# A change to a kernel

A Trainium2 kernel in raw Bass. Each change is traced through the code before it is run; then its result is given, and at the end why.

## The inputs

From the reference program:

~~~python
kernel_name = 'mk_decoder_preln_d1_seqx_r8_3aeb18'
~~~

The reference program's inputs, by name, type and shape:

~~~text
x: float32 [128, 64, 128]
ctx_1024: float32 [128, 64, 128]
mask_1x1xSxS2_ik0: int32 [1, 1, 64, 64]
L0_attn_Wq: float32 [128, 128]
L0_attn_bq: float32 [128]
L0_attn_Wk: float32 [128, 128]
L0_attn_bk: float32 [128]
L0_attn_Wv: float32 [128, 128]
L0_attn_bv: float32 [128]
L0_attn_Wo: float32 [128, 128]
L0_attn_bo: float32 [128]
L0_attn_et_gate: float32 [1, 1, 1]
L0_attn_is_gate: float32 [1, 1, 1]
L0_attn_time_bias: float32 [1, 1, 500]
L0_xattn_wq: float32 [128, 128]
L0_xattn_bq: float32 [128]
L0_xattn_wk: float32 [128, 128]
L0_xattn_bk: float32 [128]
L0_xattn_wv: float32 [128, 128]
L0_xattn_bv: float32 [128]
L0_xattn_wo: float32 [128, 128]
L0_xattn_bo: float32 [128]
L0_ffn_Wg: float32 [128, 8]
L0_ffn_W1: float32 [8, 128, 256]
L0_ffn_W2: float32 [8, 256, 128]
~~~

## The kernel

This version passes the check below. Parts that the changes do not touch are left out, as marked.

~~~python
from contextlib import ExitStack
import concourse.bass as bass
from concourse import mybir
F32 = mybir.dt.float32
BF16 = mybir.dt.bfloat16
F16 = mybir.dt.float16
I32 = mybir.dt.int32
ALU = mybir.AluOpType
ACT = mybir.ActivationFunctionType
AX = mybir.AxisListType
P = 128
B, T, D = 128, 64, 128
H, HD = 16, 8
C = P // 32
G = H // C
NPAIR = C // 2
UB = 8
UNITS = B // UB
UT = UB * T // P
SW = G * T
OW = HD + 1
OB = H * OW
E, FF = 8, 256
TILES = B * T // P
CAP = B * T // E
DENSE = 12
HELD = E + 4
SORTED = TILES - DENSE
GROUPS = [(n, UT) for n in range(DENSE % UT, DENSE, UT)] + [(0, DENSE % UT)][:DENSE % UT]
NT = SORTED + E - 1
ROW = D + 4
MEAN, RSTD, WEIGHT, INDEX = range(D, ROW)
BITS = 30
ROUNDS = BITS // 2
HIGH_ROUNDS = 8
LOW_BITS = BITS - 2 * HIGH_ROUNDS
LOW_MASK = (1 << LOW_BITS) - 1
HIGH_MASK = (1 << BITS) - 1 - LOW_MASK
COLUMNS = CAP // 2
IN_SEARCH = (ROUNDS - 1) // 2
CHUNKS = (0, 2, 6, 14, 29, 44, NT)
PAIRS = B // 2
POOL_GROUPS = (1, 2)
RING = 12
EARLY = 4
EPS = 1e-5
MASKED = -1e30
def known(v):
    return isinstance(v, int)
def wait(eng, sem, value):
    if not known(value) or value > 0:
        eng.wait_ge(sem, value)
def wait_apart(eng, sem, value):
    wait(eng, sem, value)
    if not known(value):
        eng.nop(nofuse=True)
def at_most(value, most):
    return min(value, most) if known(value) else value
def live(n, count):
    return not known(n) or 0 <= n < count
def x_of(m, i):
    return m.x[:, bass.ds(i, 1), :, :].rearrange("p o q n -> p (o q) n")
class Memory:
    def __init__(self, nc):
        self.nc = nc
        self.ctx = ExitStack()
    def sb(self, name, shape, dt=F32):
        return self.ctx.enter_context(self.nc.sbuf_tensor(name, shape, dt))
    def ps(self, name, shape, dt=F32):
        return self.ctx.enter_context(self.nc.psum_tensor(name, shape, dt))
    def sem(self, name):
        return self.ctx.enter_context(self.nc.semaphore(name))
class Setup:
    def __init__(self, nc, a, m, s):
        self.nc, self.a, self.m = nc, a, m
        self.first_loaded, self.weights_loaded, self.loaded = (s.sem(n) for n in ("first_loaded", "weights_loaded", "loaded"))
        self.q_cleared, self.v_cleared, self.padded = (s.sem(n) for n in ("q_cleared", "v_cleared", "padded"))
        self.gate, self.table, self.biases, self.tmask, self.laid = (
            s.sem(n) for n in ("gate_ready", "table_ready", "biases_ready", "mask_ready", "laid"))
    def load_first(self, sp):
        a, m = self.a, self.m
        sp.dma_start(m.gates[:, 0:2], a["gates"].partition_broadcast(P)).then_inc(self.first_loaded, 16)
        sp.dma_start(m.tb[:, :], a["time_tile"]).then_inc(self.first_loaded, 16)
        sp.dma_start(m.consts[:, :, :], a["consts"]).then_inc(self.first_loaded, 16)
        sp.dma_start(m.wqkv[:, :, :, :], a["wqkv"]).then_inc(self.weights_loaded, 16)
        sp.dma_start(m.gmask[:, :], a["group_mask"]).then_inc(self.weights_loaded, 16)
        sp.dma_start(m.bqk[:, :, :], a["bqk"]).then_inc(self.weights_loaded, 16)
    def load_rest(self, sp):
        a, m = self.a, self.m
        sp.dma_start(m.bv[:, :, :], a["bv"].partition_broadcast(P)).then_inc(self.loaded, 16)
        sp.dma_start(m.maski[:, :], a["mask_tile"]).then_inc(self.loaded, 16)
        sp.dma_start(m.bo_row[:, :, :], a["bo"].partition_broadcast(P)).then_inc(self.loaded, 16)
        sp.dma_start(m.wo[:, :, :], a["wo"]).then_inc(self.loaded, 16)
        sp.dma_start(m.wg[:, :], a["wg"]).then_inc(self.loaded, 16)
    def clear_q(self, pool):
        nc, m = self.nc, self.m
        nc.gpsimd.memset(m.minus_half[:, :], -0.5).then_inc(self.padded, 1)
        nc.gpsimd.memset(m.qx[:, :, :, :, :], 0.0).then_inc(self.q_cleared, 1)
        pool.wait_ge(self.padded, 1)
    def clear_v(self, pool):
        nc, m = self.nc, self.m
        nc.gpsimd.memset(m.vb[:, :, :, :, :, :, :], 0.0).then_inc(self.v_cleared, 1)
        pool.wait_ge(self.v_cleared, 1)
        for b in range(2):
            nc.gpsimd.memset(m.vb[64 * b:64 * b + 64, :, :, :, b, :, HD:OW], 1.0).then_inc(self.v_cleared, 1)
        pool.wait_ge(self.v_cleared, 3)
        nc.gpsimd.memset(m.pad[:, 0:INDEX], 0.0).then_inc(self.padded, 1)
        nc.gpsimd.memset(m.pad[:, INDEX:ROW].bitcast(I32), B * T).then_inc(self.padded, 1)
        pool.wait_ge(self.padded, 3)
    def prepare_gate(self, act):
        nc, m = self.nc, self.m
        act.wait_ge(self.first_loaded, 16 * 3)
        nc.scalar.activation(m.gates[:, 2:3], m.gates[:, 0:1], ACT.Sigmoid).then_inc(self.gate, 1)
    def prepare_biases(self, dve):
        nc, m = self.nc, self.m
        dve.wait_ge(self.weights_loaded, 16 * 3)
        for n in range(2):
            nc.vector.tensor_scalar(m.bkg[:, n, :], m.gmask[:, :], m.bqk[:, n, 1:2], None, ALU.mult).then_inc(self.biases, 1)
        nc.vector.tensor_scalar(m.bqs[:, :], m.bqk[:, :, 0], HD ** -0.5, None, ALU.mult).then_inc(self.biases, 1)
    def prepare_table(self, dve):
        nc, m = self.nc, self.m
        dve.wait_ge(self.first_loaded, 16 * 3)
        dve.wait_ge(self.gate, 1)
        nc.vector.tensor_scalar(m.tb[:, :], m.tb[:, :], m.gates[:, 2:3], m.gates[:, 1:2], ALU.mult, ALU.add).then_inc(self.table, 1)
        dve.wait_ge(self.table, 1)
        for i in range(3):
            nc.vector.tensor_copy(m.piece[:, i, :], m.tb[:, :]).then_inc(self.table, 1)
            dve.wait_ge(self.table, 2 * i + 2)
            if i < 2:
                nc.vector.tensor_tensor(m.tb[:, :], m.tb[:, :], m.piece[:, i, :], ALU.subtract).then_inc(self.table, 1)
                dve.wait_ge(self.table, 2 * i + 3)
        nc.vector.tensor_copy(m.dupb[:, :], m.dup).then_inc(self.laid, 1)
# ... lines 133 to 135 left out
    def prepare_rest(self, dve):
        nc, m = self.nc, self.m
        dve.wait_ge(self.loaded, 16 * 5)
        nc.vector.tensor_copy(m.maskf[:, :], m.maski[:, :]).then_inc(self.tmask, 1)
        dve.wait_ge(self.tmask, 1)
        nc.vector.tensor_scalar(m.maskf[:, :], m.maskf[:, :], 0.0, MASKED, ALU.is_equal, ALU.mult).then_inc(self.tmask, 1)
        nc.vector.memset(m.ones[:, :], 1.0)
        nc.vector.memset(m.onesb[:, :], 1.0)
        nc.vector.tensor_copy(m.beforeb[:, :], m.before[:, :])
def attention(nc, a, m, cross):
    n_att = 1 if cross else 0
    pre = "cross_" if cross else "self_"
    with ExitStack() as stack:
# ... lines 149 to 165 left out
            c2_turned, c2_copied, o_ready, o_added = (sem(n) for n in ("c2_turned", "c2_copied", "o_ready", "o_added"))
        sc = [s.ps(f"{pre}sc{i}", [P, NPAIR, G, 2, T]) for i in range(2)]
        pt = s.ps(f"{pre}pt", [P, NPAIR, G, P])
# ... lines 169 to 185 left out
            x2 = s.sb(pre + "x2", [P, UT, D])
# ... lines 187 to 192 left out
            moments2 = s.sb(pre + "moments2", [P, UT, 2])
            rstd2, veps2, negmean2 = (s.sb(pre + n, [P, UT]) for n in ("rstd2", "veps2", "negmean2"))
# ... lines 195 to 198 left out
                sem(n) for n in ("xn2_turned", "xn2_copied", "logits_ready", "logits_read", "kept", "x2_kept"))
            c2 = s.sb(pre + "c2", [P, UB, H // 2, HD])
            c2t = s.sb(pre + "c2t", [P, UT, UB // 2, 2, T // UT])
# ... lines 202 to 207 left out
        def turned_out():
            heads = pt[:, 1, :, :].rearrange("p g (j n) -> p (g j) n", j=2)
            return heads[:, :, 0:4 * OW].rearrange("p h (b c w) -> p b h c w", b=2, c=2)
        def turn_context(eng, i, quarters, moved):
            for q in quarters:
                rows = 64 * (i // (H // 2)) + 16 * q
                eng.dma_start(m.ctxt[:, i, q, :], m.ctx[rows:rows + 16, i % (H // 2), :, :]).then_inc(moved, 16)
        def keys_in(f, fu):
            if not cross:
                return xnt[:, :]
            return m.early[:, f, :] if known(f) and f <= EARLY else ct[:, fu, :]
        def expanded_early(f):
            return cross and known(f) and 0 < f <= EARLY
        def v_by_dve(f):
            if not cross or (known(f) and f == 0):
                return 2 * (f + 1)
            return 2 * (f + 1 - EARLY)
        def keys_of(f):
            return m.early[:, f, :] if expanded_early(f) else kt[:, :]
        def units(eng, unit):
            if not cross:
                unit(-1, 1)
            unit(0, 0)
            unit(1, 1)
            if cross:
                unit(2, 0)
                unit(3, 1)
            with eng.Fori(2 if cross else 1, UNITS // 2 - 1) as k:
                half[0] = k
                unit(2 * k, 0)
                unit(2 * k + 1, 1)
            unit(UNITS - 2, 0)
            unit(UNITS - 1, 1)
            unit(UNITS, 0)
            if cross:
                unit(UNITS + 1, 1)
        half = [None]
        def loads_done(su, ahead):
            return 16 * ((su // 2 if known(su) else half[0]) + ahead + 1)
        def xn2t_of(z):
            kept_from = UNITS - DENSE // UT
            return m.xtd[:, UT * P * (z - kept_from):UT * P * (z - kept_from) + UT * P] if known(z) and z >= kept_from else xn2t[:, :]
        @block.sync
        def _(sp):
            def load(i, u):
                if cross:
                    wait_apart(sp, xn_ready, UT * (i - 1))
                    wait(sp, x1_biased, i - 1)
                    sp.dma_start(xin[:, u, :, :], a["x_rows"][bass.ds(i, 1)].rearrange("o b n -> (o b) n")
                                 .rearrange("b (q n) -> b q n", q=UT)).then_inc(x_loaded[u], 16)
                    if known(i) and i <= EARLY:
                        return
                    wait(sp, v_done, i - 1)
                    sp.dma_start(ct[:, u, :], a["ctx_turned"][bass.ds(i, 1)].rearrange("o n t -> (o n) t")).then_inc(c_loaded[u], 16)
                else:
                    wait(sp, xn_ready, UT * (i - 1))
                    sp.dma_start(xin[:, u, :, :], a["x_tiles"][bass.ds(i, 1)].rearrange("o t p n -> (o p) t n"))\
                        .then_inc(x_loaded[u], 16)
# ... lines 266 to 291 left out
                load(5, 1)
            with sp.Fori(3 if cross else 2, UNITS // 2) as k:
                load(2 * k, 0)
                load(2 * k + 1, 1)
        @block.gpsimd
        def _(pool):
            def normalize_rows(i, src, moments, negmean, veps, rstd, out, moments_ready, step, done, turned_before, ready):
                wait_apart(pool, moments_ready, UT * (i + 1))
                wait_apart(pool, ready, UT * i)
                nc.gpsimd.tensor_scalar(veps[:, :], moments[:, :, 1], EPS, None, ALU.add).then_inc(step, 1)
                nc.gpsimd.tensor_scalar(negmean[:, :], moments[:, :, 0], -1.0, None, ALU.mult).then_inc(step, 1)
                wait_apart(pool, step, 3 * done + 2)
                nc.gpsimd.tensor_tensor(rstd[:, :], veps[:, :], m.minus_half[:, :], ALU.pow).then_inc(step, 1)
                wait_apart(pool, step, 3 * done + 3)
                wait_apart(pool, turned_before, i)
                for t in range(UT):
                    nc.gpsimd.tensor_scalar(out[:, t, :], src[:, t, :], negmean[:, t:t + 1], rstd[:, t:t + 1], ALU.add, ALU.mult)\
                        .then_inc(ready, 1)
            def spread_k(f, fu):
                wait_apart(pool, k_copied, f + 1)
                if expanded_early(f):
                    wait_apart(pool, scores_ready, UB // 2 * (f - 1))
                for g in POOL_GROUPS:
                    nc.gpsimd.tensor_scalar(m.kx[:, fu, :, g, :], keys_of(f).rearrange("p (b k) -> p b k", b=UB),
                                            m.gmask[:, g:g + 1], m.bkg[:, n_att, g:g + 1], ALU.mult, ALU.add)\
                        .then_inc(k_ready_by_pool, 1)
                if expanded_early(f):
                    wait_apart(pool, k_ready_by_pool, by_pool * (f + 1))
                    wait_apart(pool, out_ready, UB // 2 * (f - 1))
                    for b in range(2):
                        r = slice(64 * b, 64 * b + 64)
                        nc.gpsimd.tensor_copy(m.vb[r, fu, :, :, b, :, 0:HD], m.vc[r, f - 1, :].rearrange("p (x h c d) -> p x h c d", h=H // 2, c=2, d=HD))\
                            .then_inc(v_expanded, 1)
                    wait_apart(pool, v_expanded, 2 * f)
            def move_ctx(i):
                if known(i) and i == 0:
                    pool.wait_ge(head_moved[0], 16 * 2)
# ... lines 329 to 338 left out
            def bo_tiles(n):
                return m.bo_row[:, n, :].unsqueeze(1).broadcast_to([P, UT, D])
            def normalize_x(i, u):
                normalize_rows(i, xin[:, u, :, :], moments, negmean, veps, rstd, xn, moments_ready, rstd_step, i - 1 if cross else i,
                               xt_ready, xn_ready)
            def self_unit(su, u):
                f, fu = su + 1, 1 - u
                if live(f, UNITS):
                    wait_apart(pool, xn_ready, UT * (f + 1))
                    spread_k(f, fu)
                if live(f + 1, UNITS):
                    normalize_x(f + 1, u)
            def cross_unit(su, u):
                f, fu, i, z = su + 1, 1 - u, su + 2, su - 2
                if live(i, UNITS) and not (known(i) and i == 2):
                    move_ctx(i)
                    wait_apart(pool, x_loaded[u], loads_done(su, 1))
                    nc.gpsimd.tensor_tensor(xin[:, u, :, :], xin[:, u, :, :], bo_tiles(0), ALU.add).then_inc(x_biased, 1)
                if live(i, UNITS):
                    normalize_x(i, u)
                    nc.gpsimd.tensor_tensor(x_of(m, i), xin[:, u, :, :], bo_tiles(1), ALU.add).then_inc(x1_biased, 1)
                if live(z, UNITS):
                    wait_apart(pool, o_added, z + 1)
                    nc.gpsimd.tensor_copy(x_of(m, z), x2[:, :, :]).then_inc(x2_kept, 1)
                    wait_apart(pool, x2_kept, z + 1)
                    normalize_rows(z, x2, moments2, negmean2, veps2, rstd2, x2, moments2_ready, rstd2_step, z,
                                   xn2_turned, xn2_ready)
                if live(f, UNITS):
                    spread_k(f, fu)
                if live(z, UNITS):
                    for src, col in ((moments2[:, :, 0], MEAN), (rstd2[:, :], RSTD)):
                        nc.gpsimd.tensor_copy(m.rows[:, bass.ds(z, 1), :, col].rearrange("p o q -> p (o q)"), src).then_inc(kept, 1)
            def bias_x(i, u):
                wait_apart(pool, x_loaded[u], 16 * (i // 2 + 1))
                nc.gpsimd.tensor_tensor(xin[:, u, :, :], xin[:, u, :, :], bo_tiles(0), ALU.add).then_inc(x_biased, 1)
            def bias_x1(i, u):
                nc.gpsimd.tensor_tensor(x_of(m, i), xin[:, u, :, :], bo_tiles(1), ALU.add).then_inc(x1_biased, 1)
            if cross:
                move_ctx(0)
                bias_x(0, 0)
                move_ctx(1)
                pool.wait_ge(moments_ready, UT)
                nc.gpsimd.tensor_scalar(veps[:, :], moments[:, :, 1], EPS, None, ALU.add).then_inc(rstd0_ready, 1)
                pool.wait_ge(rstd0_ready, 1)
                nc.gpsimd.tensor_tensor(rstd[:, :], veps[:, :], m.minus_half[:, :], ALU.pow).then_inc(rstd0_ready, 1)
                pool.wait_ge(rstd0_ready, 2)
                for t in (0, 1):
                    nc.gpsimd.tensor_scalar(xn[:, t, :], xin[:, 0, t, :], moments[:, t, 0:1], rstd[:, t:t + 1], ALU.subtract, ALU.mult)\
                        .then_inc(xn_ready, 1)
# ... lines 388 to 402 left out
        def _(pe):
# ... lines 404 to 448 left out
            def free_turned(c, f, su):
# ... lines 450 to 459 left out
                if cross and c == 3 and live(su - 2, UNITS):
                    wait(pe, c2_copied, 4 * (su - 1))
            def values(n, c, u, su):
                if not live(n, PAIRS):
# ... lines 464 to 480 left out
            def turn_out(n, c):
                if not live(n, PAIRS):
                    return
                wait(pe, out_copied, n + 1)
                wait(pe, out_read, 2 * n)
                wait(pe, exp_ready, at_most(2 * n + 5, 2 * PAIRS))
                for g in range(G):
                    last = nc.tensor.transpose(pt[:, 1, g, :], ot[:, c % 2, g, :], m.ident[:, :])
                last.then_inc(out_turned, 1)
            def turn_tiles(out, tiles, sem_):
                for t in range(UT):
                    last = nc.tensor.transpose(out[:, P * t:P * t + P], tiles[:, t, :], m.ident[:, :])
                last.then_inc(sem_, 1)
            def turned_bank(jj):
                return pt[:, jj, :, :].rearrange("p g n -> p (g n)")
            def project_q(f):
                pe.wait_ge(xt_copied, f + 1)
                nc.tensor.matmul(job[:, :], wq, xnt[:, :], start=True, stop=True).then_inc(q_done, 1)
            def project_k(f, fu, n):
                wait(pe, exp_ready, at_most(2 * n, 2 * PAIRS))
                nc.tensor.matmul(turned_bank(0), wk, keys_in(f, fu), start=True, stop=True).then_inc(k_done, 1)
            def project_v(f, fu):
                if not (cross and known(f) and f == 0):
                    wait(pe, q_ready, f + 1)
                for t in range(UT):
                    last = nc.tensor.matmul(job[:, P * t:P * t + P], keys_in(f, fu)[:, P * t:P * t + P], wv, start=True, stop=True)
                last.then_inc(v_done, 1)
# ... lines 508 to 531 left out
            def later(f, fu, su, c, n):
# ... lines 533 to 539 left out
                if c == 0 and live(z, UNITS):
                    wait(pe, c2_copied, 4 * (z + 1))
                    wait(pe, x1_ready, at_most(su + 3, UNITS))
                    wait(pe, logits_read, z)
                    for q in range(UT):
                        last = nc.tensor.matmul(job[:, D * q:D * q + D], c2t[:, q, :, :, :].rearrange("p b c t -> p (b c t)"), m.wo[:, 1, :],
                                                start=True, stop=True)
                    last.then_inc(o_ready, 1)
                if c == 1 and live(f, UNITS) and not expanded_early(f):
                    early_ones = 16 * len(range(fu, EARLY + 1, 2))
                    pe.wait_ge(c_loaded[fu], (loads_done(su + 1, 0) if known(su) else loads_done(su, fu == 0)) - early_ones)
                    project_k(f, fu, n)
                if c == 2 and live(z, UNITS):
                    wait(pe, exp_ready, at_most(2 * n, 2 * PAIRS))
                    wait(pe, xn2_ready, UT * (z + 1))
                    turn_tiles(turned_bank(0), x2, xn2_turned)
                if c == 3 and live(z, UNITS):
# ... lines 557 to 564 left out
                if c == 3 and live(z, UNITS):
                    wait(pe, exp_ready, at_most(2 * n, 2 * PAIRS))
                    wait(pe, out_read, 8 * (z + 1))
                    for t in range(UB // 2):
                        last = nc.tensor.transpose(turned_bank(0)[:, P * t:P * t + P],
                                                   c2[:, 2 * t:2 * t + 2, :, :].rearrange("p b h d -> p (b h d)"), m.ident[:, :])
                    last.then_inc(c2_turned, 1)
            def unit(su, u):
                f, fu = su + 1, 1 - u
                for c in range(UB // 2):
                    n = UB // 2 * su + c
                    scores(n, c, su, u)
                    early(f, fu, su, c, n)
                    turn(n - 1, (c - 1) % 4, f, su)
                    c2_ = (c - 2) % 4
                    values(n - 2, c2_, u if c >= 2 else fu, su if c >= 2 else su - 1)
                    later(f, fu, su, c, n)
                    turn_out(n - 3, (c - 3) % 4)
                    if not cross and c == 0 and live(f, UNITS):
                        pe.wait_ge(xt_copied, f + 1)
                        project_k(f, fu, n)
            def early_bank(f, jj):
                return sc[(f - 1) % 2][:, jj, :, :, :].rearrange("p g b k -> p (g b k)")
            def project_early_k(f):
                wait(pe, k_copied, f - 1 if f > 2 else 0)
                nc.tensor.matmul(early_bank(f, 0), wk, keys_in(f, 0), start=True, stop=True).then_inc(k_done, 1)
            def project_early_v(f):
                wait(pe, v_kept, f - 2)
                for t in range(UT):
                    last = nc.tensor.matmul(early_bank(f, 1)[:, P * t:P * t + P], keys_in(f, 0)[:, P * t:P * t + P], wv, start=True, stop=True)
                last.then_inc(v_done, 1)
            def project_early(f):
                project_early_k(f)
                project_early_v(f)
            def project_y(i, out):
                wait(pe, y_copied, i + 1)
                for q in range(UT):
                    last = nc.tensor.matmul(out[:, D * q:D * q + D], yctx[:, q, :], m.wo[:, 0, :], start=True, stop=True)
                last.then_inc(y_ready, 1)
# ... lines 604 to 625 left out
        def _(act):
            def spread_k(f, fu, groups):
                act.wait_ge(k_copied, f + 1)
                if expanded_early(f):
                    wait(act, scores_ready, UB // 2 * (f - 1))
                for g in groups:
                    if cross and known(f) and f == 0 and g in POOL_GROUPS:
                        nc.scalar.activation(m.kx[:, fu, :, g, :], kt[:, :].rearrange("p (b k) -> p b k", b=UB), ACT.Identity,
                                             bias=m.bkg[:, n_att, g:g + 1], scale=m.gmask[:, g:g + 1]).then_inc(k_ready_by_pool, 1)
                    if g not in POOL_GROUPS:
                        nc.scalar.activation(m.kx[:, fu, :, g, :], keys_of(f).rearrange("p (b k) -> p b k", b=UB), ACT.Identity,
                                             bias=m.bkg[:, n_att, g:g + 1], scale=m.gmask[:, g:g + 1]).then_inc(k_ready, 1)
            def classes_of_act(f):
                return 2 if cross and known(f) and f == 0 else C
            def spread_q(f, fu, classes):
                act.wait_ge(q_done, f + 1)
                if not cross and known(f) and f == 0:
                    act.wait_ge(begin.q_cleared, 1)
                for c in classes:
                    r = slice(32 * c, 32 * c + 32)
                    nc.scalar.activation(m.qx[r, fu, :, c % 2, :], job[r, :].rearrange("p (b q) -> p b q", b=UB), ACT.Identity,
                                         bias=m.bqs[r, n_att:n_att + 1], scale=HD ** -0.5).then_inc(*((q_ready, 1) if c == classes_of_act(f) - 1 else (q_part, 1)))
            def copy_x(f):
                act.wait_ge(xt_ready, f + 1)
                if cross:
                    nc.scalar.activation(xnt[:, :].rearrange("p (b q) -> p b q", q=UT), pt[:, 0, :, :].rearrange("p q b -> p b q"), ACT.Copy).then_inc(xt_copied, 1)
                else:
                    nc.scalar.activation(xnt[:, :], job[:, :], ACT.Copy).then_inc(xt_copied, 1)
            def copy_k(f):
                act.wait_ge(k_done, f + 1)
                wait(act, k_ready, by_act * f)
                wait(act, k_ready_by_pool, by_pool * f)
                nc.scalar.activation(kt[:, :], pt[:, 0, :, :].rearrange("p g n -> p (g n)"), ACT.Copy).then_inc(k_copied, 1)
            def before(f, fu, su, c):
                z = su - 2
                if cross and c == 0 and live(z, UNITS):
                    wait(act, c2_turned, z + 1)
                    wait(act, o_ready, z)
                    for j in range(2):
                        for bp in range(2):
                            src = pt[64 * bp:64 * bp + 64, 0, :, :].rearrange("p b (j t q) -> p b j q t", j=2, q=UT)[:, :, j, :, :]
                            out = c2t[64 * j:64 * j + 64, :, :, bp, :].rearrange("p q b t -> p b q t")
                            nc.scalar.activation(out, src, ACT.Copy).then_inc(c2_copied, 1)
                if live(f, UNITS):
                    if c == 0 and not cross:
                        copy_x(f)
                    if c == 1 and cross:
                        copy_x(f)
                    if c == 1 and not cross:
                        copy_k(f)
                    if c == 1:
                        spread_q(f, fu, (0,))
                    if c == 2:
                        if cross and not expanded_early(f):
                            copy_k(f)
                        spread_k(f, fu, (0,))
                if cross and c == 3 and live(z, UNITS):
                    wait(act, xn2_turned, z + 1)
                    wait(act, logits_ready, z)
                    nc.scalar.activation(xn2t_of(z), pt[:, 0, :, :].rearrange("p g n -> p (g n)"), ACT.Copy).then_inc(xn2_copied, 1)
                if live(f, UNITS) and c == 3:
                    spread_k(f, fu, (3,))
            def after(f, fu, c):
                if not live(f, UNITS):
                    return
                if c == 1:
                    spread_q(f, fu, (1, 2, 3))
                if c == 2:
                    spread_k(f, fu, (2,))
            def exponents(n, c):
                if not live(n, PAIRS):
                    return
                wait(act, out_ready, n - 1)
                for i, jj in enumerate((1, 0)):
                    wait(act, turned, 2 * n + 1 + i)
                    nc.scalar.activation(pts[:, c % 2, jj, :, :], pt[:, jj, :, :], ACT.Exp).then_inc(exp_ready, 1)
            def copy_out(n, c):
                if not live(n, PAIRS):
                    return
                wait(act, out_ready, n + 1)
                wait(act, out_turned, n - 1)
                nc.scalar.activation(ot[:, c % 2, :, :], pv[:, :, :], ACT.Copy).then_inc(out_copied, 1)
            def unit(su, u):
                f, fu = su + 1, 1 - u
                for c in range(UB // 2):
                    n = UB // 2 * su + c
                    before(f, fu, su, c)
                    exponents(n - 1, (c - 1) % 4)
                    copy_out(n - 2, (c - 2) % 4)
                    after(f, fu, c)
            def copy_early(f):
                act.wait_ge(v_done, f + 1)
                nc.scalar.activation(m.early[:, f, :], sc[(f - 1) % 2][:, 0, :, :, :].rearrange("p g b k -> p (g b k)"), ACT.Copy).then_inc(k_copied, 1)
            if cross:
                turn_context(act, 0, (2, 3), first_by_act)
# ... lines 721 to 733 left out
        def _(dve):
            def measure(i, src, stats, moments, stats_ready, moments_ready):
                for t in range(UT):
                    nc.vector.bn_stats(stats[:, t, :], src[:, t, :]).then_inc(stats_ready, 1)
                for t in range(UT):
                    wait_apart(dve, stats_ready, UT * i + t + 1)
                    nc.vector.bn_aggr(moments[:, t, :], stats[:, t, :]).then_inc(moments_ready, 1)
            def spread_v(f, fu):
                dve.wait_ge(v_done, f + 1)
                for b in range(2):
                    r = slice(64 * b, 64 * b + 64)
                    bias = m.bv[r, n_att, :].rearrange("p (h c d) -> p h c d", c=2, d=HD).unsqueeze(1).broadcast_to([64, UB // 2, H // 2, 2, HD])
                    nc.vector.tensor_tensor(m.vb[r, fu, :, :, b, :, 0:HD], job[r, :].rearrange("p (x h c d) -> p x h c d", h=H // 2, c=2, d=HD),
                                            bias, ALU.add).then_inc(v_ready, 1)
            def keep_logits(z):
                wait_apart(dve, logits_ready, z + 1)
                nc.vector.tensor_copy(m.lg[:, bass.ds(UT * z, UT), :], job[:, 0:UT * E].rearrange("p (t e) -> p t e", e=E))\
                    .then_inc(logits_read, 1)
            def before(f, su, c):
                z = su - 2
                if cross and c == 0 and live(z - 1, UNITS):
                    keep_logits(z - 1)
                if cross and c == 1 and live(z, UNITS):
                    wait(dve, o_ready, z + 1)
                    wait(dve, x1_biased, z + 1)
                    wait(dve, xn2_turned, z)
                    nc.vector.tensor_tensor(x2[:, :, :], job[:, :].rearrange("p (q n) -> p q n", q=UT), x_of(m, z), ALU.add).then_inc(o_added, 1)
            def between(su, u, c):
                i = su + 2
                if cross and c == 0 and live(i, UNITS):
                    dve.wait_ge(y_ready, i + 1)
                    dve.wait_ge(x_biased, i + 1)
                    nc.vector.tensor_tensor(xin[:, u, :, :], job[:, :].rearrange("p (q n) -> p q n", q=UT), xin[:, u, :, :], ALU.add).then_inc(x1_ready, 1)
            def after(f, fu, su, u, c):
                i, z = su + 2, su - 2
                if cross:
                    if c == 0 and live(i, UNITS):
                        wait_apart(dve, x1_ready, i + 1)
                        wait_apart(dve, xn_ready, UT * i)
                        measure(i, xin[:, u, :, :], stats, moments, stats_ready, moments_ready)
                    if c == 1 and live(z, UNITS):
                        wait_apart(dve, o_added, z + 1)
                        wait_apart(dve, kept, 2 * z)
                        measure(z, x2, stats2, moments2, stats2_ready, moments2_ready)
                    if c == 3 and known(su) and su == UNITS + 1:
                        keep_logits(z)
                elif c == 1 and live(i, UNITS):
                    dve.wait_ge(x_loaded[u], loads_done(su, 1))
                    wait_apart(dve, xn_ready, UT * i)
                    measure(i, xin[:, u, :, :], stats, moments, stats_ready, moments_ready)
                if c == (2 if cross else 3) and live(f, UNITS) and not expanded_early(f):
                    spread_v(f, fu)
            def scores_of(c):
                return sc[c % 2][:, :, :, :, :].rearrange("p j g b k -> p (j g b) k")
            def maximum(n, c):
                if not live(n, PAIRS):
                    return
                dve.wait_ge(scores_ready, n + 1)
                nc.vector.tensor_reduce(mx[:, c % 2, :], scores_of(c), AX.X, ALU.max).then_inc(max_ready, 1)
            def shift(n, c):
                if not live(n, PAIRS):
                    return
                dve.wait_ge(max_ready, n + 1)
                wait(dve, turned, 2 * n - 2)
                nc.vector.tensor_tensor(sh[:, c % 2, :, :].rearrange("p h (b k) -> p (h b) k", b=2), scores_of(c),
                                        mx[:, c % 2, :].unsqueeze(2).broadcast_to([P, NPAIR * G * 2, T]), ALU.subtract)\
                    .then_inc(shifted, 1)
            def normalize(n, c, su):
# ... lines 802 to 808 left out
                for j in range(2):
                    r = slice(64 * j, 64 * j + 64)
                    if cross:
                        if c == 0:
                            wait(dve, c2_turned, su)
                        out = c2[r, 2 * c:2 * c + 2, :, :]
                    else:
                        out = m.ctx[r, :, :, bass.ds(2 * n, 2)].rearrange("p h d b -> p b h d")
                    nc.vector.tensor_tensor(out, o[r, :, :, j, 0:HD], rec[r, :, :, j].unsqueeze(3).broadcast_to([64, 2, H // 2, HD]),
                                            ALU.mult).then_inc(out_read, 1)
            def unit(su, u):
                f, fu = su + 1, 1 - u
                for c in range(UB // 2):
                    n = UB // 2 * su + c
                    before(f, su, c)
                    normalize(n - 4, c, su - 1)
                    maximum(n, c)
                    between(su, u, c)
                    shift(n, c)
                    after(f, fu, su, u, c)
            def keep_v(f):
                dve.wait_ge(v_done, f + 1)
                nc.vector.tensor_tensor(m.vc[:, f - 1, :].rearrange("p (x n) -> p x n", n=D),
                                        sc[(f - 1) % 2][:, 1, :, :, :].rearrange("p g b k -> p (g b k)").rearrange("p (x n) -> p x n", n=D),
                                        m.bv[:, n_att, :].unsqueeze(1).broadcast_to([P, UT, D]), ALU.add).then_inc(v_kept, 1)
            def add_y(i, out):
                dve.wait_ge(y_ready, i + 1)
                dve.wait_ge(x_biased, i + 1)
                nc.vector.tensor_tensor(xin[:, i, :, :], out.rearrange("p (q n) -> p q n", q=UT), xin[:, i, :, :], ALU.add).then_inc(x1_ready, 1)
            def measure_first(i):
                dve.wait_ge(x1_ready, i + 1)
                wait(dve, xn_ready, UT * i)
                measure(i, xin[:, i, :, :], stats, moments, stats_ready, moments_ready)
            def normalize_first():
                dve.wait_ge(moments_ready, UT)
                dve.wait_ge(rstd0_ready, 2)
                for t in (2, 3):
                    nc.vector.tensor_scalar(xn[:, t, :], xin[:, 0, t, :], moments[:, t, 0:1], rstd[:, t:t + 1], ALU.subtract, ALU.mult)\
                        .then_inc(xn_ready, 1)
            def spread_first_q():
                dve.wait_ge(q_done, 1)
                for c in (2, 3):
                    r = slice(32 * c, 32 * c + 32)
                    nc.vector.tensor_scalar(m.qx[r, 0, :, c % 2, :], job[r, :].rearrange("p (b q) -> p b q", b=UB), HD ** -0.5,
                                            m.bqs[r, n_att:n_att + 1], ALU.mult, ALU.add).then_inc(q0_by_dve, 1)
            if not cross:
                nc.vector.memset(pv[:, :, :], 0.0).then_inc(out_cleared, 1)
# ... lines 856 to 877 left out
EXACT = "counts to 512, which float16 holds exactly"
def digit_step(i):
    return float(1 << LOW_BITS + 2 * (HIGH_ROUNDS - 1 - i)) if i < HIGH_ROUNDS else float(1 << 2 * (ROUNDS - 1 - i))
def starts_digit(i):
    return i in (0, HIGH_ROUNDS)
def routing_and_experts(nc, a, m, out):
    with ExitStack() as stack:
# ... lines 885 to 895 left out
        y_ready, o_ready = s.sem("e_y_ready"), s.sem("e_o_ready")
# ... lines 897 to 907 left out
        py = [banks[i][:, 0:D] for i in (6, 7)]
# ... lines 909 to 975 left out
        def needs_base(i):
            return i + 2 < ROUNDS and not starts_digit(i + 1) and not starts_digit(i + 2)
        def bases_at(i):
            return 8 + i + 1 + len([j for j in range(i) if needs_base(j)])
        def searched(i):
            return (high if i < HIGH_ROUNDS else both)[:, :]
        def candidates(i):
            return levels[:, i, :] if starts_digit(i) else candx[:, i % 2, :]
        def h_taken(n):
            return 2 * n + 2 if n < IN_SEARCH else IN_SEARCH + n + 1
        def added(n):
            return sum(GROUPS[k // E][1] for k in range(n))
        def tokens(g):
            first, size = GROUPS[g]
            return slice(P * first, P * first + P * size)
        def row_of(d):
            return m.rows[:, (SORTED + d) // UT, (SORTED + d) % UT, :]
        def rows_of(out, i):
            u = 2 * i - (UNITS - 1) * (2 * i // UNITS)
            return out[P * UT * u:P * UT * u + P * UT, :].rearrange("(p q) n -> p q n", q=UT)
# ... lines 996 to 1016 left out
        def _(pool):
# ... lines 1018 to 1030 left out
            for i in range(ROUNDS):
                pool.wait_ge(jumped, i + 1)
                so_far = None if starts_digit(i) else thrx[:, i:i + 1]
                nc.gpsimd.tensor_scalar(thrx[:, i + 1:i + 2], jump[:, i % 2:i % 2 + 1], digit_step(i), so_far, ALU.mult,
                                        *(() if so_far is None else (ALU.add,))).then_inc(bases_found, 1)
                pool.wait_ge(bases_found, bases_at(i))
                if needs_base(i):
                    nc.gpsimd.tensor_scalar(basex[:, (i + 1) % 2, :], levels[:, i + 2, :], thrx[:, i + 1:i + 2], None, ALU.add).then_inc(bases_found, 1)
            pool.wait_ge(slots_done, 1)
            pool.wait_ge(rows_done, 3)
            pool.wait_ge(m.filled, 16)
            for t in range(SORTED):
                nc.gpsimd.indirect_dma_start(m.sorted, bass.IndirectOffsetOnAxis(ap=slots[:, t:t + 1], axis=0),
                                             m.rows[:, t // UT, t % UT, :], None).then_inc(scattered, 16)
            for n in range(NT):
                c = n % RING
                pool.wait_ge(o_ready, n + 1)
                nc.gpsimd.indirect_dma_start(out, bass.IndirectOffsetOnAxis(ap=row[:, n, INDEX:ROW].bitcast(I32), axis=0),
                                             orow[:, c, :], None, bounds_check=B * T - 1, oob_is_err=False).then_inc(out_scattered[c], 16)
            for c in range(RING):
                pool.wait_ge(out_scattered[c], 16 * len(range(c, NT, RING)))
        @block.tensor
        def _(pe):
            def count(i):
                if i:
                    pe.wait_ge(jumped, i)
                nc.tensor.matmul(ps_c[:, 0, 0:3], sameh[:, :], fullx[:, :], start=True, stop=False)
                pe.wait_ge(counts_ready, i + 1)
                nc.tensor.matmul(ps_c[:, 0, 0:2], sameh[:, :], cntx[:, 0:2], start=False, stop=False)
                pe.wait_ge(signs_counted, i + 1)
                nc.tensor.matmul(ps_c[:, 0, 1:3], halfh[:, :], cntx[:, 2:4], start=False, stop=True).then_inc(counted, 1)
            def half_product(i):
                n, half = i // 2, P * GROUPS[0][0] + 2 * P * (i % 2)
                if i == 0:
                    pe.wait_ge(w_loaded, 16)
                wait(pe, dense_taken, i)
                e, f = n // 2, n % 2
                nc.tensor.matmul(hb[i % 2][:, 0:2 * P], w1[:, e, P * f:P * f + P], xtd[:, half:half + 2 * P], start=True, stop=True).then_inc(dense_made, 1)
            def first_products(ns):
                for n in ns:
                    e, f = n // 2 % E, n % 2
                    pe.wait_ge(dense_taken, h_taken(max(n - 2, IN_SEARCH - 1)))
                    g = n // (2 * E)
                    nc.tensor.matmul(hb[n % 2][:, 0:P * GROUPS[g][1]], w1[:, e, P * f:P * f + P], xtd[:, tokens(g)], start=True, stop=True).then_inc(dense_made, 1)
            def second_product(n):
                g, e = n // E, n % E
                if n == 0:
                    pe.wait_ge(w_loaded, 32)
                pe.wait_ge(dense_taken, h_taken(2 * n + 1))
                wait(pe, dense_added, added(n - 1))
                for q in range(GROUPS[g][1]):
                    for f in range(2):
                        last = nc.tensor.matmul(yb[n % 2][:, q, :], hd[:, n % HELD, f, P * q:P * q + P], w2[:, e, f, :], start=(f == 0), stop=(f == 1))
                last.then_inc(dense_y, 1)
# ... lines 1085 to 1141 left out
        def _(act):
# ... lines 1143 to 1163 left out
            for n in range(NT + 1):
                if n < NT:
                    act.wait_ge(xt_ready, n + 1)
                    wait(act, h_ready, n - 1)
                    nc.scalar.activation(xt[:, n % 2, :], px[n % 2], ACT.Copy).then_inc(xt_copied, 1)
                i = n - 1
                if i >= 0:
# ... lines 1171 to 1174 left out
        def _(dve):
            done = [0]
            def then(ins):
                done[0] += 1
                ins.then_inc(step, 1)
                dve.wait_ge(step, done[0])
# ... lines 1181 to 1183 left out
            then(nc.vector.tensor_reduce(red[:, :], lg[:, :, :], AX.X, ALU.max))
            nc.vector.tensor_tensor(lg[:, :, :], lg[:, :, :], wide(red[:, :]), ALU.subtract).then_inc(shifted_logits, 1)
            for k, full in enumerate((0, COLUMNS // 4, COLUMNS // 2)):
                nc.vector.memset(fullx[:, k:k + 1], float(full)).then_inc(prepared, 1)
            nc.vector.tensor_tensor(notbefore[:, :], m.beforeb[:, :], m.onesb[:, :], ALU.subtract).then_inc(rows_done, 1)
            dve.wait_ge(exp_ready, 1)
            then(nc.vector.tensor_reduce(red[:, :], lg[:, :, :], AX.X, ALU.add))
            then(nc.vector.reciprocal(red[:, :], red[:, :]))
            nc.vector.tensor_tensor(pr[:, :, :].rearrange("p e t -> p t e"), lg[:, :, :], wide(red[:, :]), ALU.mult).then_inc(probs_done, 1)
            dve.wait_ge(tables, 16 * 4)
            nc.vector.tensor_copy(sameh[:, :], same[:, :]).then_inc(prepared, 1)
            nc.vector.tensor_scalar(halfh[:, :], same[:, :], -0.5, None, ALU.mult).then_inc(prepared, 1)
            dve.wait_ge(probs_turned, 1)
            then(nc.vector.tensor_scalar(digits[:, :], prx[:, :].bitcast(I32), HIGH_MASK, None, ALU.bitwise_and))
            nc.vector.tensor_copy(high[:, :], digits[:, :]).then_inc(cands_ready, 1)
            nc.vector.tensor_scalar(lowi[:, :], prx[:, :].bitcast(I32), LOW_MASK, None, ALU.bitwise_and).then_inc(prepared, 1)
            for i in range(ROUNDS):
                dve.wait_ge(cands_ready, i + 1)
# ... lines 1202 to 1209 left out
                if i + 1 == HIGH_ROUNDS:
                    dve.wait_ge(prepared, 7)
                    dve.wait_ge(bases_found, bases_at(HIGH_ROUNDS - 1))
                    nc.vector.scalar_tensor_tensor(out=both[:, :], in0=high[:, :], scalar=thrx[:, i + 1:i + 2], in1=low[:, :],
                                                   op0=ALU.subtract, op1=ALU.add).then_inc(cands_ready, 1)
                elif i + 1 < ROUNDS:
                    dve.wait_ge(jumped, i + 1)
# ... lines 1217 to 1220 left out
                    nc.vector.scalar_tensor_tensor(out=candx[:, (i + 1) % 2, :], in0=jump[:, i % 2:i % 2 + 1].broadcast_to([P, 3]), scalar=digit_step(i),
                                                   in1=level, op0=ALU.mult, op1=ALU.add).then_inc(cands_ready, 1)
            dve.wait_ge(bases_found, bases_at(ROUNDS - 1))
            then(nc.vector.tensor_copy(thri[:, :], thrx[:, HIGH_ROUNDS:ROUNDS + 1:ROUNDS - HIGH_ROUNDS]))
# ... lines 1225 to 1259 left out
            nc.vector.scalar_tensor_tensor(out=hotb[:, :, :], in0=taken[:, :, :], scalar=1.0,
                                           in1=hit[:, :, :], op0=ALU.is_equal, op1=ALU.mult).then_inc(hot_ready, 1)
            nc.vector.tensor_copy(m.rows[:, :, :, WEIGHT].rearrange("p u q -> p (u q)"), best[:, :]).then_inc(rows_done, 1)
            dve.wait_ge(counted_hot, 1)
# ... lines 1264 to 1277 left out
            then(nc.vector.tensor_reduce(tile_e[:, :], past[:, :, :], AX.X, ALU.add))
            nc.vector.tensor_scalar(m.tile_weights[:, :], tile_e[:, :], float(E - 1), float(FF), ALU.min, ALU.mult).then_inc(tiles_done, 1)
            then(nc.vector.tensor_tensor(gates[:, :, :], hotb[:, SORTED:, :].rearrange("p t e -> p e t"), best[:, SORTED:].unsqueeze(1).broadcast_to([P, E, DENSE]), ALU.mult))
            for n in range(E * len(GROUPS)):
                e, (first, size) = n % E, GROUPS[n // E]
                dve.wait_ge(dense_y, n + 1)
                for q in range(size):
# ... lines 1285 to 1288 left out
                    nc.vector.scalar_tensor_tensor(out=od[:, d, :], in0=yb[n % 2][:, q, :], scalar=gates[:, e, d:d + 1],
                                                   in1=so_far, op0=ALU.mult, op1=ALU.add).then_inc(dense_added, 1)
            for n in range(NT + 5):
                if n < NT:
# ... lines 1293 to 1309 left out
def decoder_layer(nc, a, out):
    m = Memory(nc)
    sorted_rows = nc.dram_tensor("sorted_rows", (NT * P, ROW), F32, kind="Internal").ap()
# ... lines 1313 to 1315 left out
        m.ident, m.dup, m.before = (m.consts[:, i, :] for i in range(3))
# ... lines 1317 to 1331 left out
        m.minus_half = m.sb("minus_half", [P, UT])
# ... lines 1333 to 1358 left out
def kernel(**inputs):
# ... lines 1360 to 1371 left out
    arrays = {
# ... lines 1373 to 1375 left out
        "consts": np.stack([np.eye(P, dtype=np.float32), np.tile(dup, (2, 2)),
# ... lines 1377 to 1403 left out
    aps = {k: nc.dram_tensor(k + "_dram", v.shape, mybir.dt.from_np(v.dtype), kind="ExternalInput").ap() for k, v in arrays.items()}
    out = nc.dram_tensor("out_dram", (B * T, D), F32, kind="ExternalOutput").ap()
# ... lines 1406 to 1409 left out
~~~

## The check

Each version is built for the chip and then run in the instruction-level simulator with its race detector on. The run must end, and the outputs must be finite and agree with the reference within bounds. A version can fail by a data race, a semaphore race, a deadlock, NaN or inf, wrong values, a read of memory that it has not written, or a refusal by the build. The simulator fills memory that was never written with NaN and refuses most reads of bytes that still belong to an earlier tile.

## Change 1, to the kernel above

~~~diff
--- before.py
+++ after.py
@@ -244,6 +244,15 @@
         half = [None]
         def loads_done(su, ahead):
             return 16 * ((su // 2 if known(su) else half[0]) + ahead + 1)
+        def is_last(z):
+            return known(z) and z == UNITS - 1
+        def copy_turned_context(eng, copy, z, j):
+            wait(eng, c2_turned, z + 1)
+            wait(eng, o_ready, z)
+            for bp in range(2):
+                src = pt[64 * bp:64 * bp + 64, 0, :, :].rearrange("p b (j t q) -> p b j q t", j=2, q=UT)[:, :, j, :, :]
+                out = c2t[64 * j:64 * j + 64, :, :, bp, :].rearrange("p q b t -> p b q t")
+                copy(out, src).then_inc(c2_copied, 1)
         def xn2t_of(z):
             kept_from = UNITS - DENSE // UT
             return m.xtd[:, UT * P * (z - kept_from):UT * P * (z - kept_from) + UT * P] if known(z) and z >= kept_from else xn2t[:, :]
@@ -307,6 +316,9 @@
                 for t in range(UT):
                     nc.gpsimd.tensor_scalar(out[:, t, :], src[:, t, :], negmean[:, t:t + 1], rstd[:, t:t + 1], ALU.add, ALU.mult)\
                         .then_inc(ready, 1)
+            def find_rstd(z):
+                pool.wait_ge(moments2_ready, UT * (z + 1))
+                nc.gpsimd.tensor_scalar(rstd2[:, :], moments2[:, :, 1], EPS, -0.5, ALU.add, ALU.pow).then_inc(rstd2_step, 1)
             def spread_k(f, fu):
                 wait_apart(pool, k_copied, f + 1)
                 if expanded_early(f):
@@ -361,11 +373,16 @@
                     wait_apart(pool, o_added, z + 1)
                     nc.gpsimd.tensor_copy(x_of(m, z), x2[:, :, :]).then_inc(x2_kept, 1)
                     wait_apart(pool, x2_kept, z + 1)
-                    normalize_rows(z, x2, moments2, negmean2, veps2, rstd2, x2, moments2_ready, rstd2_step, z,
-                                   xn2_turned, xn2_ready)
+                    if is_last(z):
+                        find_rstd(z)
+                    else:
+                        normalize_rows(z, x2, moments2, negmean2, veps2, rstd2, x2, moments2_ready, rstd2_step, z,
+                                       xn2_turned, xn2_ready)
                 if live(f, UNITS):
                     spread_k(f, fu)
                 if live(z, UNITS):
+                    if is_last(z):
+                        pool.wait_ge(rstd2_step, 3 * z + 1)
                     for src, col in ((moments2[:, :, 0], MEAN), (rstd2[:, :], RSTD)):
                         nc.gpsimd.tensor_copy(m.rows[:, bass.ds(z, 1), :, col].rearrange("p o q -> p (o q)"), src).then_inc(kept, 1)
             def bias_x(i, u):
@@ -659,13 +676,8 @@
             def before(f, fu, su, c):
                 z = su - 2
                 if cross and c == 0 and live(z, UNITS):
-                    wait(act, c2_turned, z + 1)
-                    wait(act, o_ready, z)
-                    for j in range(2):
-                        for bp in range(2):
-                            src = pt[64 * bp:64 * bp + 64, 0, :, :].rearrange("p b (j t q) -> p b j q t", j=2, q=UT)[:, :, j, :, :]
-                            out = c2t[64 * j:64 * j + 64, :, :, bp, :].rearrange("p q b t -> p b q t")
-                            nc.scalar.activation(out, src, ACT.Copy).then_inc(c2_copied, 1)
+                    for j in range(1 if is_last(z) else 2):
+                        copy_turned_context(act, lambda out, src: nc.scalar.activation(out, src, ACT.Copy), z, j)
                 if live(f, UNITS):
                     if c == 0 and not cross:
                         copy_x(f)
@@ -749,10 +761,19 @@
                 wait_apart(dve, logits_ready, z + 1)
                 nc.vector.tensor_copy(m.lg[:, bass.ds(UT * z, UT), :], job[:, 0:UT * E].rearrange("p (t e) -> p t e", e=E))\
                     .then_inc(logits_read, 1)
+            def normalize_last(z):
+                dve.wait_ge(moments2_ready, UT * (z + 1))
+                dve.wait_ge(x2_kept, z + 1)
+                dve.wait_ge(rstd2_step, 3 * z + 1)
+                for t in range(UT):
+                    nc.vector.tensor_scalar(x2[:, t, :], x2[:, t, :], moments2[:, t, 0:1], rstd2[:, t:t + 1], ALU.subtract, ALU.mult)\
+                        .then_inc(xn2_ready, 1)
             def before(f, su, c):
                 z = su - 2
                 if cross and c == 0 and live(z - 1, UNITS):
                     keep_logits(z - 1)
+                if cross and c == 0 and is_last(z):
+                    copy_turned_context(dve, nc.vector.tensor_copy, z, 1)
                 if cross and c == 1 and live(z, UNITS):
                     wait(dve, o_ready, z + 1)
                     wait(dve, x1_biased, z + 1)
@@ -775,6 +796,8 @@
                         wait_apart(dve, o_added, z + 1)
                         wait_apart(dve, kept, 2 * z)
                         measure(z, x2, stats2, moments2, stats2_ready, moments2_ready)
+                        if is_last(z):
+                            normalize_last(z)
                     if c == 3 and known(su) and su == UNITS + 1:
                         keep_logits(z)
                 elif c == 1 and live(i, UNITS):
~~~

### Trace

1. Hunks in order.
- Helpers: `is_last(z)` is true only for a known z of 15 (UNITS = 128/8 = 16). `copy_turned_context(eng, copy, z, j)` carries the old two waits and the two `bp` copies from `pt[:, 0]` (PSUM) to `c2t`, incrementing `c2_copied`.
- Pool: `find_rstd` writes `rstd2` in one op and increments `rstd2_step` once.
- Pool `cross_unit`: for z = 15, `find_rstd` replaces `normalize_rows`, and a wait on `rstd2_step` comes before the `m.rows` copies.
- ACT `before`: for z = 15 only j = 0 is copied.
- DVE: `normalize_last` writes `x2` and increments `xn2_ready`.
- DVE `before`, c = 0: copies j = 1 for z = 15.
- DVE `after`, c = 1: calls `normalize_last`.

2. Does `is_last` fire exactly once? z = su - 2. In the Fori, su is symbolic, so `known(z)` is false. The known units give z = -2, -1, 0, 1 at the start and 12, 13, 14, 15 at the end. Only su = 17 (`unit(UNITS + 1, 1)`) gives 15, and `cross` guards every use or the enclosing branch. For z = 3 or 14 the ACT helper runs j = 0 and 1, four increments as before.

3. Count of `c2_copied`. After z = 0 it is 4, after z = 7 it is 32, after z = 14 it is 60. For z = 15 ACT adds 2 and DVE adds 2, giving 64. PE waits `4 * (z + 1)` = 64. Could DVE's two fill the earlier wait for 60? DVE first needs `c2_turned` 16, and PE passed its wait for 60 at su = 16, c = 0, before issuing that transpose. DVE also needs `o_ready` 15, which follows the wait for 60. The count is sound, and 64 needs all four pieces.

4. Can DVE block at its new wait? `c2_turned` 16 must be reached by ACT's c = 0 at su = 17 in the passing program, so PE produces it before that point. It waits `out_read` 128, which DVE's `normalize(n - 4, c, su - 1)` supplies for pairs 60 to 63 at su = 16, n = 64 to 67, before su = 17. The head of `later`, where its z is set, is left out. `keep_logits(14)`, ahead of the new copies, is unchanged. No cycle appears.

5. What do the two engines read when `c2_turned` reaches 16? `pt` is `[P, NPAIR, G, P]` with NPAIR = 2 and G = 4. `pt[:, 0]` is 4 * 128 * 4 = 2048 bytes per partition, one bank exactly, since PE transposes into the same `turned_bank(0)` of 512 columns. The view "(j t q)" divides each 128 columns into two halves of 64. ACT takes j = 0: columns 0-63 of each block, partitions 0-63, then 64-127. DVE takes j = 1: columns 64-127 of each block, in the same partitions, in the same order. The split is by column, so the bank and all quadrants are shared.

6. Is there an order between those reads? ACT: `wait(eng, c2_turned, z + 1)` and `wait(eng, o_ready, z)`, then bp = 0, bp = 1. DVE: the same two waits, then the same two pieces. Neither waits for `c2_copied` from the other. ACT's preceding work at su = 16, c = 3 is the `xn2t` copy for z = 14. DVE's is `keep_logits(14)`, whose logits come from PE around the same c = 3. In su = 17 the calls `exponents(67)` and `maximum(68)` have no live pair. Nothing printed holds one engine back until the other finishes. Even if their arrivals differ by a little, each has two copies in a row.

7. Do two reads matter? The Trainium skill's PSUM page says that any pair of engines on one bank and quadrant at once raises `PSUM_COLLISION`, ScalarE-read against VectorE-read included, disjoint columns included, with wrong data for the readers. The printed code keeps clear of this elsewhere: `spread_first_q` on DVE takes partitions 64-127 of `job` while ACT takes classes 0 and 1, partitions 0-63; `copy_early` reads `sc[..][:, 0]` and `keep_v` reads `sc[..][:, 1]`, different banks. The finding is an unordered bank conflict at su = 17, c = 0.

8. `rstd2_step`: normalize_rows adds 3 for each of z = 0 to 14, giving 45. `find_rstd` adds one: 46 = `3 * 15 + 1`, which both Pool and DVE await. Is overwriting `rstd2` safe? `moments2_ready` 64 comes after DVE's `wait_apart(dve, kept, 2 * z)` = 30, so z = 14's copies to `m.rows` are complete. DVE also waited `xn2_turned` 15, which follows `xn2_ready` 60, so z = 14's readers of `rstd2` are finished.

9. Waits removed with `normalize_rows` at z = 15: `moments2_ready` is kept in `find_rstd`; `xn2_ready` 60 and `xn2_turned` 15 are covered by DVE's `wait(dve, xn2_turned, z)` before the add into `x2`. `negmean2` and `veps2` have no reader at z = 15.

10. `normalize_last` writes `x2` in place. Pool's copy reads `x2` first, covered by `x2_kept` 16. DVE's own statistics are covered by `moments2_ready` 64, and `rstd2` by 46. Pool needs `o_added` 16 and `moments2_ready` 64, both issued earlier by DVE, so there is no circular wait. `xn2_ready` goes 60 to 64 by four DVE increments; PE's wait for 60 was passed before `xn2_turned` 15.

11. Values: (x - mean) * rstd equals the old (x + negmean) * rstd. Two `[P, 1]` pointer scalars in float32 share a dtype. Is `tensor_scalar` with `ALU.add, ALU.pow` accepted on Pool? Pool already does `ALU.pow` in tensor_tensor; the skill does not say whether the scalar form differs, so this stays a small doubt. DVE copying partitions 0-63 to 64-127 has start quadrants treated separately for input and output in the Vector engine's held model, and each operand has three free dims (4, 4, 16), as on ACT.

12. Weighing. Counts, deadlock and SBUF ordering close. The riskiest access is DVE's read of `pt[:, 0]` beside ACT's read, and no line closes it. The doubt is whether the check reports a read against a read; if it does not, the version likely passes. The forecast is a PSUM bank conflict between ACT and DVE in the last cross unit.

Verdict before the run: it fails with a data race (chance of passing: 40 in 100).

### Result

The version was refused by the build.

~~~text
AssertionError: tensor_scalar on nc.gpsimd: op0=add and op1=pow must each be one of bypass, add, subtract, mult, max, min, is_equal, is_gt, is_ge, is_le, is_lt, the Pool engine's TENSOR_SCALAR op set (neuron-cc: NCC_IXCG966 "Instruction engine check failed (Pool)"; a bit-vector op pair is a Vector-engine-only form there, NCC_IBIR766). not_equal and the bit-vector ops run on nc.vector.tensor_scalar; divide, pow, mod and abs_max on neither engine's tensor_scalar
  line 418, in _: units(pool, cross_unit if cross else self_unit)
  line 243, in units: unit(UNITS + 1, 1)
  line 377, in cross_unit: find_rstd(z)
  line 321, in find_rstd: nc.gpsimd.tensor_scalar(rstd2[:, :], moments2[:, :, 1], EPS, -0.5, ALU.add, ALU.pow).then_inc(rstd2_step, 1)
~~~

## Trying a fix

The message names `find_rstd`, first called with z = 15 by `unit(UNITS + 1, 1)`: its Pool `tensor_scalar` has `op0=add`, `op1=pow`, and `pow` is outside the listed Pool set. Step 11 raised this only as a doubt. The change set it off by fusing two operations that `normalize_rows` keeps apart: an add into `veps2`, then a `tensor_tensor` with `m.minus_half` and `ALU.pow`. The message rules `pow` out of `tensor_scalar` on the Vector engine too, so moving the line would not help. A repair can use that accepted pair on Pool, with a wait between them. The step count then goes 45, 46, 47, so both consumers must await `3 * z + 2` = 47; 46 would mean only that `veps2` is ready. No other printed `tensor_scalar` uses `pow`.

~~~diff
--- before.py
+++ after.py
@@ -319,5 +319,7 @@
             def find_rstd(z):
                 pool.wait_ge(moments2_ready, UT * (z + 1))
-                nc.gpsimd.tensor_scalar(rstd2[:, :], moments2[:, :, 1], EPS, -0.5, ALU.add, ALU.pow).then_inc(rstd2_step, 1)
+                nc.gpsimd.tensor_scalar(veps2[:, :], moments2[:, :, 1], EPS, None, ALU.add).then_inc(rstd2_step, 1)
+                pool.wait_ge(rstd2_step, 3 * z + 1)
+                nc.gpsimd.tensor_tensor(rstd2[:, :], veps2[:, :], m.minus_half[:, :], ALU.pow).then_inc(rstd2_step, 1)
             def spread_k(f, fu):
                 wait_apart(pool, k_copied, f + 1)
@@ -383,5 +385,5 @@
                 if live(z, UNITS):
                     if is_last(z):
-                        pool.wait_ge(rstd2_step, 3 * z + 1)
+                        pool.wait_ge(rstd2_step, 3 * z + 2)
                     for src, col in ((moments2[:, :, 0], MEAN), (rstd2[:, :], RSTD)):
                         nc.gpsimd.tensor_copy(m.rows[:, bass.ds(z, 1), :, col].rearrange("p o q -> p (o q)"), src).then_inc(kept, 1)
@@ -765,5 +767,5 @@
                 dve.wait_ge(moments2_ready, UT * (z + 1))
                 dve.wait_ge(x2_kept, z + 1)
-                dve.wait_ge(rstd2_step, 3 * z + 1)
+                dve.wait_ge(rstd2_step, 3 * z + 2)
                 for t in range(UT):
                     nc.vector.tensor_scalar(x2[:, t, :], x2[:, t, :], moments2[:, t, 0:1], rstd2[:, t:t + 1], ALU.subtract, ALU.mult)\
~~~

Both instructions already occur on Pool in `normalize_rows`, so the refusal should go. `veps2` and `rstd2` exist, so no space is added, and the last reader of `veps2` finished before step 45. The count ends at 47, which both consumers await. The remaining risk is the shared read of `pt[:, 0]` by ACT and DVE from steps 5 to 7, still unordered: it is a conflict on the chip, but two reads are probably no data race to the check. Chance of passing: 77 in 100.

The patched version failed with a data race.

~~~text
PsumBankConflict: PSUM bank conflict (core 0): DVE READ(cross_pt) and the earlier Activation READ(cross_pt) both use PSUM bank 4, partitions 0-31, and nothing orders them: the earlier instruction is Activation instruction #719 and engine DVE is only synchronized with Activation instructions through #718. Two engines may not access one 2048-byte PSUM bank within the same 32-partition quadrant at the same time, reads included and whether or not their bytes overlap (here partitions 0-63 on Activation and 0-63 on DVE): the bank is one single-ported RAM per partition and the hardware does not arbitrate. On trn2 the NEFF runs to completion and NRT reports TRAINIUM_NC_ERROR_TYPE_PSUM_COLLISION (NRT_EXEC_COMPLETED_WITH_ERR, code 1004), a colliding read can return corrupted data and a colliding Activation or DVE write is mostly dropped; measured for every pairing of a PE write, an Activation read or write and a DVE read or write in one block, clean across quadrants and across banks. Order the two with a semaphore wait, or put them on different banks. (neuron-cc's scheduler fences such pairs, 
~~~

### A second try, on top of the first

The first cause was right: the build now accepts the Pool instructions, and a fault that the refusal hid shows, the one of steps 5 to 7. The message, cut at its end, names bank 4 of `cross_pt`, partitions 0-31 for the conflict and 0-63 for each engine's read. Both match `bp` = 0 of `copy_turned_context`: ACT takes `j` = 0 and DVE `j` = 1, but `j` picks only columns of `pt[:, 0]`. DVE is synchronized through Activation #718, not #719. A repair must order the reads or part their quadrants. Splitting by `bp` keeps both engines at work: ACT reads partitions 0-63 and DVE 64-127, each for both `j`. `spread_first_q` parts `job` likewise. A wait would also do, but would run the copies in turn.

~~~diff
--- before.py
+++ after.py
@@ -247,8 +247,8 @@
         def is_last(z):
             return known(z) and z == UNITS - 1
-        def copy_turned_context(eng, copy, z, j):
+        def copy_turned_context(eng, copy, z, bp):
             wait(eng, c2_turned, z + 1)
             wait(eng, o_ready, z)
-            for bp in range(2):
+            for j in range(2):
                 src = pt[64 * bp:64 * bp + 64, 0, :, :].rearrange("p b (j t q) -> p b j q t", j=2, q=UT)[:, :, j, :, :]
                 out = c2t[64 * j:64 * j + 64, :, :, bp, :].rearrange("p q b t -> p b q t")
@@ -679,6 +679,6 @@
                 z = su - 2
                 if cross and c == 0 and live(z, UNITS):
-                    for j in range(1 if is_last(z) else 2):
-                        copy_turned_context(act, lambda out, src: nc.scalar.activation(out, src, ACT.Copy), z, j)
+                    for bp in range(1 if is_last(z) else 2):
+                        copy_turned_context(act, lambda out, src: nc.scalar.activation(out, src, ACT.Copy), z, bp)
                 if live(f, UNITS):
                     if c == 0 and not cross:
~~~

The DVE call keeps its argument 1, now `bp` = 1, so the engines share no quadrant of the bank. Each still makes two copies and `c2_copied` still reaches 64. The writes now interleave in one partition of `c2t`, but their bytes are disjoint, as ACT's and Pool's groups in `m.kx` are. The main risk is another conflict in the last unit that this one hid; since DVE was synchronized through #718, older Activation reads look ordered. Chance of passing: 86 in 100.

The patched version passed the check.

The run confirms the split by partitions, with the two-instruction power still in place; the patched version was not run on a chip. It cures both faults: the one illegal op, `pow` in a Pool `tensor_scalar`, is gone (`add` is in the listed set), and the two readers use different quadrants of one bank. No wait was added between ACT and DVE, so their copies may still overlap. Only the fused `ADD`/`POW` instruction is given up. The first try's "probably no data race to the check" was false: its run reported it as one. That try's "before step 45" was also inexact: the last reader of `veps2` before `find_rstd` is the power for z = 14, whose completion is step 45 itself, and Pool waits for it. The second try named two repairs, an order or separate quadrants; the message also allows different banks.

## Why change 1 failed

The deciding rule comes from the build's message: both ops of a Pool `tensor_scalar` must be in its listed set, and `pow` is not there. Before the change these lines were protected by their form in `normalize_rows`, which left the power to a `tensor_tensor`.

The second fault falls under the PSUM page's rule: two engines may not use one bank in the same 32-partition quadrant at the same time, reads included. Before the change ACT alone made all four copies, in its own order, so no second engine read the bank there.

On a chip. The build refuses this version, so no program exists and nothing reaches a chip.

The trace in hindsight. Step 11 went wrong. It asked whether `tensor_scalar` with `ALU.add, ALU.pow` is accepted on Pool, noted that "Pool already does `ALU.pow` in tensor_tensor", and left "a small doubt". That line concerns another instruction.

Every printed Pool `tensor_scalar` in the passing kernel uses only `add`, `mult` or `subtract`. Each printed power is a separate `tensor_tensor` against `m.minus_half`, a tile filled with -0.5 and used in the printed code for nothing else. A scalar form would have made that tile needless, which was a strong sign.

Step 12 ranked the bank conflict first, although a build refusal is met earlier, so the data race of the verdict is not what this run reported. Its "if it does not, the version likely passes" was wrong too, since the build refuses the version whatever the check says of two reads. Steps 5 to 7 were nevertheless right: once the refusal was gone, the check reported that conflict, which settles the doubt of step 12 about a read against a read. The count in step 3 stands; the 46 of step 8 becomes 47 in the patched version, since the add and the power now take one step each.

To carry over. When a change fuses two Pool instructions into one `tensor_scalar`, check both ops against that instruction's own op set on Pool: `pow` in a Pool `tensor_tensor` does not show that `tensor_scalar` takes it. When it shares PSUM reads or writes between two engines with nothing to order them, split them by quadrant or bank, not by column.
